# A change to a kernel

A Trainium2 kernel in Tile for eight cores. Each change is traced through the code before it is run; then its result is given, and at the end why.

## The inputs

From the reference program:

~~~python
kernel_name = 'mk_flamingo_gated_d1_seqx_r8_21f7b5'
~~~

The reference program's inputs, by name, type and shape, before any split over the cores:

~~~text
x: bfloat16 [64, 64, 256]
ctx_2048: bfloat16 [64, 64, 256]
g_xattn: bfloat16 [1]
g_ffn: bfloat16 [1]
L0_xattn_Wq: bfloat16 [256, 256]
L0_xattn_Wk: bfloat16 [256, 256]
L0_xattn_Wv: bfloat16 [256, 256]
L0_ffn_w_gate: bfloat16 [1024, 256]
L0_ffn_w_up: bfloat16 [1024, 256]
L0_ffn_w_down: bfloat16 [256, 1024]
~~~

## The kernel

This version passes the check below.

~~~python
import ml_dtypes
import numpy as np
from concourse import mybir
from concourse.kernels.custom_comms.operand import get_peer_info
from concourse.libnrt import ArmIdentity
BF = mybir.dt.bfloat16
F32 = mybir.dt.float32
ALU = mybir.AluOpType
ACT = mybir.ActivationFunctionType
CORES = ("core_a", "core_b", "hbm")
N_ARMS = 128
def input_shard_spec():
    return {
        "x": (CORES, None, None),
        "ctx_2048": (CORES, None, None),
        "L0_ffn_w_gate": (CORES, None),
        "L0_ffn_w_up": (CORES, None),
        "L0_ffn_w_down": (None, CORES),
    }
def _constants():
    p = np.arange(128)
    ones8 = ((p[:, None] // 8) == (np.arange(32)[None, :] % 16)) * 0.125
    back = (np.arange(128)[:, None] % 32) == (p[None, :] // 8)
    mean = np.full((128, 128), 1.0 / 256)
    cdiag = np.eye(128) - 1.0 / 256
    coff = np.full((128, 128), -1.0 / 256)
    masks = np.zeros((128, 4))
    for j in range(4):
        masks[:, j] = ((p // 8) % 4) == j
    return np.concatenate([np.eye(128), back, mean, cdiag, coff, ones8, masks], axis=1).astype(ml_dtypes.bfloat16)
def kernel(tc, ins, outs):
    nc = tc.nc
    x_in, c_in, out = ins["x"], ins["ctx_2048"], outs[0]
    groups = [list(range(8))]
    pa_of = {ArmIdentity(k, n=N_ARMS).logical: ArmIdentity(k, n=N_ARMS).pa for k in range(N_ARMS)}
    with (
        tc.sbuf_pool(name="const", bufs=1) as cp,
        tc.sbuf_pool(name="work", bufs=1) as wp,
        tc.psum_pool(name="psA", bufs=2) as psA,
        tc.psum_pool(name="psB", bufs=4) as psB,
    ):
        def bigps(name):
            return psA.tile([128, 2, 512], F32, tag="A", name=name)
        def ps(shape, dt, name):
            return psB.tile(shape, dt, tag="B", name=name)
        wall = wp.tile([128, 8, 768], BF, name="wall")
        recv = wp.tile([128, 8, 4, 256], BF, name="recv")
        with tc.collective(replica_groups=groups, shared_outs=[wall[:], recv[:]], sems=4) as cc:
            x = wp.tile([128, 4, 256], BF, name="x")
            ctx = wp.tile([128, 4, 256], BF, name="ctx")
            wq = wp.tile([128, 2, 256], BF, name="wq")
            wk = wp.tile([128, 2, 256], BF, name="wk")
            wv = wp.tile([128, 2, 256], BF, name="wv")
            wgu = wp.tile([128, 2, 256], BF, name="wgu")
            wd = wp.tile([128, 2, 128], BF, name="wd")
            cons = cp.tile([128, 5 * 128 + 36], BF, name="cons")
            gg = cp.tile([128, 2], BF, name="gg")
            table = nc.inline_tensor(_constants(), name="own_consts")
            xr = x_in[:, :, :].rearrange("(t b) n d -> (b n) t d", b=2)
            cr = c_in[:, :, :].rearrange("(t b) n d -> (b n) t d", b=2)
            nc.sync.dma_start(x[:], xr)
            nc.scalar.dma_start(cons[:], table[:])
            nc.sync.dma_start(ctx[:], cr)
            nc.scalar.dma_start(wk[:], ins["L0_xattn_Wk"][:, :].rearrange("(o p) i -> p o i", p=128))
            nc.sync.dma_start(wq[:], ins["L0_xattn_Wq"][:, :].rearrange("(o p) i -> p o i", p=128))
            nc.scalar.dma_start(wv[:], ins["L0_xattn_Wv"][:, :].rearrange("(o p) i -> p o i", p=128))
            nc.sync.dma_start(gg[:, 0:1], ins["g_xattn"][None, :].to_broadcast([128, 1]))
            nc.sync.dma_start(gg[:, 1:2], ins["g_ffn"][None, :].to_broadcast([128, 1]))
            nc.sync.dma_start(wgu[:, 0, :], ins["L0_ffn_w_gate"][:, :])
            nc.sync.dma_start(wgu[:, 1, :], ins["L0_ffn_w_up"][:, :])
            nc.sync.dma_start(wd[:], ins["L0_ffn_w_down"][:, :].rearrange("(o p) i -> p o i", p=128))
            ident = cons[:, 0:128]
            back = cons[:, 128:256]
            meanm = cons[:, 256:384]
            cdiag = cons[:, 384:512]
            coff = cons[:, 512:640]
            ones8 = cons[:, 640:672]
            masks = cp.tile([128, 4], F32, name="masks")
            nc.gpsimd.tensor_copy(masks[:], cons[:, 672:676])
            tg = cp.tile([128, 2], F32, name="tg")
            nc.scalar.preload_act_table_set("natural_log_exp_and_others")
            eps = cp.tile([128, 2], F32, name="eps")
            nc.gpsimd.memset(eps[:, 0:1], 1e-6)
            nc.gpsimd.memset(eps[:, 1:2], 1e-5)
            vb = wp.tile([128, 4, 16, 2, 9], BF, name="vb")
            nc.gpsimd.memset(vb[:], 1.0)
            def rsqrt(dst, src, e, tmp):
                nc.scalar.activation(tmp, src, ACT.Ln, bias=eps[:, e : e + 1])
                nc.scalar.activation(dst, tmp, ACT.Exp, scale=-0.5)
            st = wp.tile([128, 4, 6], F32, name="st")
            mv = wp.tile([128, 4, 2], F32, name="mv")
            rs1 = wp.tile([128, 4], F32, name="rs1")
            xn = wp.tile([128, 4, 256], BF, name="xn")
            def ln1(hf):
                ts = range(hf * 2, hf * 2 + 2)
                for t in ts:
                    nc.vector.bn_stats(st[:, t, :], x[:, t, :])
                for t in ts:
                    nc.vector.bn_aggr(mv[:, t, :], st[:, t, :])
                hs = slice(hf * 2, hf * 2 + 2)
                rsqrt(rs1[:, hs], mv[:, hs, 1], 1, rs1[:, hs])
                for t in ts:
                    nc.vector.tensor_scalar(xn[:, t, :], x[:, t, :], mv[:, t, 0:1], rs1[:, t : t + 1], ALU.subtract, ALU.mult)
            def transpose_to(dst_copy, blocks, name):
                pt = ps([128, 1024], BF, name)
                for i, b in enumerate(blocks):
                    nc.tensor.transpose(pt[:, i * 128 : (i + 1) * 128], b, ident)
                dst_copy(pt[:, : len(blocks) * 128])
            cT = wp.tile([128, 2, 512], BF, name="cT")
            xT = wp.tile([128, 2, 512], BF, name="xT")
            wqT = wp.tile([128, 2, 256], BF, name="wqT")
            wkT = wp.tile([128, 2, 2, 256], BF, name="wkT")
            def rows_to_cols(src, dst, hf, name):
                transpose_to(
                    lambda p: nc.vector.tensor_copy(
                        dst[:, :, hf * 256 : (hf + 1) * 256], p.rearrange("p (a b) -> p a b", a=2)),
                    [src[:, t, ib * 128 : (ib + 1) * 128] for ib in range(2) for t in (hf * 2, hf * 2 + 1)], name)
            kn = wp.tile([128, 2, 512], BF, name="kn")
            qn = wp.tile([128, 2, 512], BF, name="qn")
            qm = wp.tile([128, 2, 4, 512], BF, name="qm")
            def qk(hf):
                tk = slice(hf * 256, (hf + 1) * 256)
                kq = bigps("kq")
                sq = wp.tile([128, 2, 512], BF, name="sq", bufs=2)
                ss = ps([128, 256], F32, "ss")
                for which in range(2):
                    rhs = (cT, xT)[which]
                    for ft in range(2):
                        for ib in range(2):
                            w = (wkT[:, ib, 0, :], wqT[:, ib, :])[which]
                            nc.tensor.matmul(
                                kq[:, which, ft * 256 : (ft + 1) * 256], w[:, ft * 128 : (ft + 1) * 128], rhs[:, ib, tk],
                                start=ib == 0, stop=ib == 1)
                    nc.scalar.activation(sq[:, which, :], kq[:, which, :], ACT.Square)
                    for ft in range(2):
                        r0 = which * 64 + ft * 32
                        nc.tensor.matmul(ss[r0 : r0 + 32, :], ones8, sq[:, which, ft * 256 : (ft + 1) * 256],
                                         start=True, stop=True)
                lnq = wp.tile([128, 256], F32, name="lnq", bufs=2)
                rstd = wp.tile([128, 256], BF, name="rstd", bufs=2)
                rsqrt(rstd[:], ss[:], 0, lnq[:])
                for which in (1, 0):
                    rbs = wp.tile([128, 512], BF, name="rbs", bufs=3)
                    for ft in range(2):
                        r0 = which * 64 + ft * 32
                        rb = ps([128, 256], F32, "rb")
                        nc.tensor.matmul(rb[:], back[r0 : r0 + 32, :], rstd[r0 : r0 + 32, :], start=True, stop=True)
                        nc.scalar.copy(rbs[:, ft * 256 : (ft + 1) * 256], rb[:])
                    nc.vector.tensor_tensor(
                        (kn, qn)[which][:, :, tk], kq[:, which, :].rearrange("p (f n) -> p f n", f=2),
                        rbs[:].rearrange("p (f n) -> p f n", f=2), ALU.mult)
                    if which == 1:
                        for j in range(4):
                            nc.vector.tensor_scalar(qm[:, :, j, tk], qn[:, :, tk], masks[:, j : j + 1], None, ALU.mult)
            def values(hf):
                pv = ps([128, 2, 256], F32, "pv")
                for t in range(2):
                    for ib in range(2):
                        c0 = hf * 256 + t * 128
                        nc.tensor.matmul(pv[:, t, :], cT[:, ib, c0 : c0 + 128], wkT[:, ib, 1, :], start=ib == 0, stop=ib == 1)
                for t in range(2):
                    nc.vector.tensor_scalar(
                        vb[:, hf * 2 + t, :, :, 0:8].rearrange("p i f d -> p f i d"),
                        pv[:, t, :].rearrange("p (f i d) -> p f i d", f=2, d=8), tg[:, 0:1], None, ALU.mult)
            ex = wp.tile([128, 4, 4, 4, 2, 64], BF, name="ex")
            on = wp.tile([128, 4, 2, 128], BF, name="on")
            x2 = wp.tile([128, 2, 512], BF, name="x2")
            rec = wp.tile([128, 4, 2, 16], F32, name="rec")
            def scores(t):
                for gg2 in range(2):
                    sp = bigps("s")
                    for gi in range(2):
                        g = gg2 * 2 + gi
                        for ft in range(2):
                            for b in range(2):
                                tok = slice(t * 128 + b * 64, t * 128 + b * 64 + 64)
                                nc.tensor.matmul(
                                    sp[b * 64 : (b + 1) * 64, gi].rearrange("p (j f n) -> p j f n", j=4, f=2)[:, :, ft, :],
                                    kn[g * 32 : (g + 1) * 32, ft, tok],
                                    qm[g * 32 : (g + 1) * 32, ft, :, tok],
                                    start=True, stop=True)
                    nc.scalar.activation(
                        ex[:, t, gg2 * 2 : gg2 * 2 + 2].rearrange("p g j f n -> p g (j f n)"), sp[:], ACT.Exp, scale=8.0**-0.5)
            def mix(t):
                po = [ps([128, 16, 18], F32, "po") for _ in range(2)]
                for i in range(16):
                    for b in range(2):
                        sl = slice(b * 64, (b + 1) * 64)
                        nc.tensor.matmul(
                            po[b][:, i, :], ex[sl, t, i // 4, i % 4].rearrange("p f n -> p (f n)"),
                            vb[sl, t, i].rearrange("p f d -> p (f d)"), start=True, stop=True)
                for b in range(2):
                    for ft in range(2):
                        sl = slice(ft * 64, (ft + 1) * 64)
                        rc = rec[sl, t, b, :]
                        nc.vector.reciprocal(rc, po[b][sl, :, ft * 9 + 8])
                        nc.vector.tensor_tensor(
                            on[sl, t, b, :].rearrange("p (i d) -> p i d", d=8), po[b][sl, :, ft * 9 : ft * 9 + 8],
                            rc.unsqueeze(2).to_broadcast([64, 16, 8]), ALU.mult)
            def residual(t):
                px = ps([128, 2, 128], F32, "px")
                for ft in range(2):
                    nc.tensor.matmul(px[:, ft, :], x[:, t, ft * 128 : (ft + 1) * 128], ident,
                                     start=ft == 0, stop=False, skip_group_check=True)
                for b in range(2):
                    nc.tensor.matmul(
                        px[:, :, b * 64 : (b + 1) * 64], on[:, t, b, :], ident.rearrange("p (h n) -> p h n", h=2),
                        start=False, stop=b == 1, skip_group_check=True)
                nc.vector.tensor_copy(x2[:, :, t * 128 : (t + 1) * 128], px[:])
            xn2 = wp.tile([128, 2, 512], BF, name="xn2")
            hid = wp.tile([128, 8, 512], BF, name="hid")
            res = wp.tile([128, 4, 256], BF, name="res")
            def ln2(hf):
                tk = slice(hf * 256, (hf + 1) * 256)
                pc = ps([128, 2, 256], F32, "pc")
                for o in range(2):
                    for i in range(2):
                        nc.tensor.matmul(pc[:, o, :], cdiag if o == i else coff, x2[:, i, tk],
                                         start=i == 0 and o == 0, stop=i == 1, skip_group_check=True)
                sq = wp.tile([128, 2, 256], BF, name="sq2", bufs=2)
                nc.scalar.activation(sq[:], pc[:], ACT.Square)
                pvv = ps([128, 256], F32, "pvv")
                for i in range(2):
                    nc.tensor.matmul(pvv[:], meanm, sq[:, i, :], start=i == 0, stop=i == 1)
                r2 = wp.tile([128, 256], F32, name="r2", bufs=2)
                rsqrt(r2[:], pvv[:], 1, r2[:])
                nc.vector.tensor_tensor(xn2[:, :, tk], pc[:], r2[:].unsqueeze(1).to_broadcast([128, 2, 256]), ALU.mult)
            def ffn_hidden(hf):
                tk = slice(hf * 256, (hf + 1) * 256)
                for hb in range(4):
                    gu = bigps("gu")
                    for wi in range(2):
                        for k in range(2):
                            for ib in range(2):
                                c0 = wi * 256 + ib * 128
                                nc.tensor.matmul(gu[:, wi, k * 256 : (k + 1) * 256], wall[:, hb * 2 + k, c0 : c0 + 128],
                                                 xn2[:, ib, tk], start=ib == 0, stop=ib == 1)
                    sl = wp.tile([128, 2, 256], BF, name="sl", bufs=3)
                    nc.scalar.activation(sl[:], gu[:, 0, :].rearrange("p (k n) -> p k n", k=2), ACT.Silu)
                    nc.vector.tensor_tensor(hid[:, hb * 2 : hb * 2 + 2, tk], gu[:, 1, :].rearrange("p (k n) -> p k n", k=2),
                                            sl[:], ALU.mult)
            def ffn_out(tt):
                po = ps([128, 256], F32, "pd")
                tk = slice(tt * 128, (tt + 1) * 128)
                for ft in range(2):
                    nc.tensor.matmul(po[:, ft * 128 : (ft + 1) * 128], x2[:, ft, tk], ident,
                                     start=ft == 0, stop=False, skip_group_check=True)
                for o in range(8):
                    nc.tensor.matmul(po[:], hid[:, o, tk], wall[:, o, 512:768], start=False, stop=o == 7, skip_group_check=True)
                nc.vector.tensor_copy(res[:, tt, :], po[:])
            orr = out[:, :, :].rearrange("(r t b) n d -> (b n) r t d", r=8, b=2)
            first = [True]
            def send(sem, tiles):
                hs = slice(tiles[0], tiles[-1] + 1)
                for arm in tc.SwitchCoreId([mybir.EngineType.Pool, mybir.EngineType.SP], n=N_ARMS):
                    rank = arm.logical % 8
                    if rank != 0:
                        peer = get_peer_info(arm.pa, pa_of[arm.logical - rank])
                        cc.remote_dma(
                            recv[:, rank, hs, :], res[:, hs, :], remote_sem=cc.sems[sem],
                            pid=peer.peer_pid, routing_id=peer.peer_routing_id, dma_engine_mask=peer.peer_dma_mask)
                    else:
                        total = sum(
                            bin(get_peer_info(pa_of[arm.logical + r], arm.pa).peer_dma_mask).count("1") for r in range(1, 8))
                        cc.wait_inc(cc.sems[sem], total, acquire=[recv[:, :, hs, :]])
                        nc.sync.dma_start(orr[:, 0, hs, :], res[:, hs, :])
                        for t in tiles:
                            nc.sync.dma_start(orr[:, 1:8, t, :], recv[:, 1:8, t, :])
            ln1(0)
            for wi, w in enumerate((wk, wv)):
                transpose_to(
                    lambda p, wi=wi: nc.scalar.copy(
                        wkT[:, :, :, wi * 128 : (wi + 1) * 128],
                        p.rearrange("p (i f two) -> p i two f", i=2, two=2)),
                    [w[:, ob, ib * 128 : (ib + 1) * 128] for ib in range(2) for ob in range(2)], "tw")
            rows_to_cols(ctx, cT, 0, "tc")
            rows_to_cols(xn, xT, 0, "tx")
            transpose_to(
                lambda p: nc.scalar.copy(wqT[:], p.rearrange("p (a b) -> p a b", a=2)),
                [wq[:, ob, ib * 128 : (ib + 1) * 128] for ib in range(2) for ob in range(2)], "twq")
            nc.scalar.activation(tg[:], gg[:], ACT.Exp, scale=2.0)
            nc.vector.tensor_scalar(tg[:], tg[:], 1.0, None, ALU.add)
            nc.vector.reciprocal(tg[:], tg[:])
            nc.vector.tensor_scalar(tg[:], tg[:], -2.0, 1.0, ALU.mult, ALU.add)
            qk(0)
            values(0)
            mine = wp.tile([128, 768], BF, name="mine")
            pt = ps([128, 1024], BF, "tffn")
            for wi in range(2):
                for ib in range(2):
                    nc.tensor.transpose(pt[:, (wi * 2 + ib) * 128 : (wi * 2 + ib + 1) * 128],
                                        wgu[:, wi, ib * 128 : (ib + 1) * 128], ident)
            for o in range(2):
                nc.tensor.transpose(pt[:, (4 + o) * 128 : (5 + o) * 128], wd[:, o, :], ident)
            nc.scalar.copy(mine[:, 0:512], pt[:, 0:512])
            nc.scalar.activation(mine[:, 512:768], pt[:, 512:768], ACT.Copy, scale=tg[:, 1:2])
            cc.remote_dma_broadcast_einops(wall[:], mine[:], remote_sem=cc.sems[0], repeat="R p f -> S p R f")
            cc.wait_inc(cc.sems[0], 16, acquire=[wall[:]])
            ln1(1)
            rows_to_cols(ctx, cT, 1, "tc")
            rows_to_cols(xn, xT, 1, "tx")
            scores(0)
            qk(1)
            values(1)
            mix(0)
            scores(1)
            residual(0)
            mix(1)
            residual(1)
            scores(2)
            ln2(0)
            mix(2)
            scores(3)
            residual(2)
            mix(3)
            residual(3)
            ln2(1)
            ffn_hidden(0)
            ffn_out(0)
            ffn_out(1)
            send(1, [0, 1])
            ffn_hidden(1)
            ffn_out(2)
            send(2, [2])
            ffn_out(3)
            send(3, [3])
~~~

## The check

Each version is built for the chip and then run in the instruction-level simulator with its race detector on. The run must end, and the outputs must be finite and agree with the reference within bounds. A version can fail by a data race, a semaphore race, a deadlock, NaN or inf, wrong values, a read of memory that it has not written, or a refusal by the build. The simulator fills memory that was never written with NaN and refuses most reads of bytes that still belong to an earlier tile. Tile gives a tile its slot at its first write; tiles of one tag take their slots in the order in which the code first writes them, while other ready work may be reordered; a deadlock over slots is found when the kernel is built.

## Change 1, to the kernel above

~~~diff
--- before.py
+++ after.py
@@ -21,13 +21,8 @@
     p = np.arange(128)
     ones8 = ((p[:, None] // 8) == (np.arange(32)[None, :] % 16)) * 0.125
     back = (np.arange(128)[:, None] % 32) == (p[None, :] // 8)
-    mean = np.full((128, 128), 1.0 / 256)
-    cdiag = np.eye(128) - 1.0 / 256
-    coff = np.full((128, 128), -1.0 / 256)
-    masks = np.zeros((128, 4))
-    for j in range(4):
-        masks[:, j] = ((p // 8) % 4) == j
-    return np.concatenate([np.eye(128), back, mean, cdiag, coff, ones8, masks], axis=1).astype(ml_dtypes.bfloat16)
+    masks = ((p[:, None] // 8) % 4) == np.arange(4)[None, :]
+    return np.concatenate([np.eye(128), back, ones8, masks], axis=1).astype(ml_dtypes.bfloat16)
 def kernel(tc, ins, outs):
     nc = tc.nc
     x_in, c_in, out = ins["x"], ins["ctx_2048"], outs[0]
@@ -49,21 +44,22 @@
             x = wp.tile([128, 4, 256], BF, name="x")
             ctx = wp.tile([128, 4, 256], BF, name="ctx")
             wq = wp.tile([128, 2, 256], BF, name="wq")
-            wk = wp.tile([128, 2, 256], BF, name="wk")
-            wv = wp.tile([128, 2, 256], BF, name="wv")
+            wkv = wp.tile([128, 2, 2, 256], BF, name="wkv")
             wgu = wp.tile([128, 2, 256], BF, name="wgu")
             wd = wp.tile([128, 2, 128], BF, name="wd")
-            cons = cp.tile([128, 5 * 128 + 36], BF, name="cons")
+            cons = cp.tile([128, 292], BF, name="cons")
             gg = cp.tile([128, 2], BF, name="gg")
             table = nc.inline_tensor(_constants(), name="own_consts")
             xr = x_in[:, :, :].rearrange("(t b) n d -> (b n) t d", b=2)
             cr = c_in[:, :, :].rearrange("(t b) n d -> (b n) t d", b=2)
-            nc.sync.dma_start(x[:], xr)
+            nc.sync.dma_start(x[:, 0:2, :], xr[:, 0:2, :])
             nc.scalar.dma_start(cons[:], table[:])
-            nc.sync.dma_start(ctx[:], cr)
-            nc.scalar.dma_start(wk[:], ins["L0_xattn_Wk"][:, :].rearrange("(o p) i -> p o i", p=128))
-            nc.sync.dma_start(wq[:], ins["L0_xattn_Wq"][:, :].rearrange("(o p) i -> p o i", p=128))
-            nc.scalar.dma_start(wv[:], ins["L0_xattn_Wv"][:, :].rearrange("(o p) i -> p o i", p=128))
+            nc.sync.dma_start(wkv[:, 0], ins["L0_xattn_Wk"][:, :].rearrange("(p two) i -> p two i", two=2))
+            nc.scalar.dma_start(wkv[:, 1], ins["L0_xattn_Wv"][:, :].rearrange("(p two) i -> p two i", two=2))
+            nc.sync.dma_start(ctx[:, 0:2, :], cr[:, 0:2, :])
+            nc.scalar.dma_start(wq[:], ins["L0_xattn_Wq"][:, :].rearrange("(o p) i -> p o i", p=128))
+            nc.sync.dma_start(x[:, 2:4, :], xr[:, 2:4, :])
+            nc.sync.dma_start(ctx[:, 2:4, :], cr[:, 2:4, :])
             nc.sync.dma_start(gg[:, 0:1], ins["g_xattn"][None, :].to_broadcast([128, 1]))
             nc.sync.dma_start(gg[:, 1:2], ins["g_ffn"][None, :].to_broadcast([128, 1]))
             nc.sync.dma_start(wgu[:, 0, :], ins["L0_ffn_w_gate"][:, :])
@@ -71,19 +67,18 @@
             nc.sync.dma_start(wd[:], ins["L0_ffn_w_down"][:, :].rearrange("(o p) i -> p o i", p=128))
             ident = cons[:, 0:128]
             back = cons[:, 128:256]
-            meanm = cons[:, 256:384]
-            cdiag = cons[:, 384:512]
-            coff = cons[:, 512:640]
-            ones8 = cons[:, 640:672]
+            ones8 = cons[:, 256:288]
             masks = cp.tile([128, 4], F32, name="masks")
-            nc.gpsimd.tensor_copy(masks[:], cons[:, 672:676])
             tg = cp.tile([128, 2], F32, name="tg")
-            nc.scalar.preload_act_table_set("natural_log_exp_and_others")
             eps = cp.tile([128, 2], F32, name="eps")
+            neghalf = cp.tile([128, 1], F32, name="neghalf")
+            nc.gpsimd.memset(neghalf[:], -0.5)
             nc.gpsimd.memset(eps[:, 0:1], 1e-6)
             nc.gpsimd.memset(eps[:, 1:2], 1e-5)
-            vb = wp.tile([128, 4, 16, 2, 9], BF, name="vb")
+            vb = wp.tile([128, 4, 32, 9], BF, name="vb")
             nc.gpsimd.memset(vb[:], 1.0)
+            nc.gpsimd.tensor_copy(masks[:], cons[:, 288:292])
+            nc.scalar.preload_act_table_set("natural_log_exp_and_others")
             def rsqrt(dst, src, e, tmp):
                 nc.scalar.activation(tmp, src, ACT.Ln, bias=eps[:, e : e + 1])
                 nc.scalar.activation(dst, tmp, ACT.Exp, scale=-0.5)
@@ -91,15 +86,15 @@
             mv = wp.tile([128, 4, 2], F32, name="mv")
             rs1 = wp.tile([128, 4], F32, name="rs1")
             xn = wp.tile([128, 4, 256], BF, name="xn")
-            def ln1(hf):
-                ts = range(hf * 2, hf * 2 + 2)
-                for t in ts:
+            def ln1_stats(hf):
+                for t in (hf * 2, hf * 2 + 1):
                     nc.vector.bn_stats(st[:, t, :], x[:, t, :])
-                for t in ts:
+                for t in (hf * 2, hf * 2 + 1):
                     nc.vector.bn_aggr(mv[:, t, :], st[:, t, :])
                 hs = slice(hf * 2, hf * 2 + 2)
                 rsqrt(rs1[:, hs], mv[:, hs, 1], 1, rs1[:, hs])
-                for t in ts:
+            def ln1_apply(hf):
+                for t in (hf * 2, hf * 2 + 1):
                     nc.vector.tensor_scalar(xn[:, t, :], x[:, t, :], mv[:, t, 0:1], rs1[:, t : t + 1], ALU.subtract, ALU.mult)
             def transpose_to(dst_copy, blocks, name):
                 pt = ps([128, 1024], BF, name)
@@ -109,145 +104,153 @@
             cT = wp.tile([128, 2, 512], BF, name="cT")
             xT = wp.tile([128, 2, 512], BF, name="xT")
             wqT = wp.tile([128, 2, 256], BF, name="wqT")
-            wkT = wp.tile([128, 2, 2, 256], BF, name="wkT")
+            wkT = wp.tile([128, 2, 256], BF, name="wkT")
+            wvT = wp.tile([128, 2, 256], BF, name="wvT")
             def rows_to_cols(src, dst, hf, name):
                 transpose_to(
                     lambda p: nc.vector.tensor_copy(
                         dst[:, :, hf * 256 : (hf + 1) * 256], p.rearrange("p (a b) -> p a b", a=2)),
                     [src[:, t, ib * 128 : (ib + 1) * 128] for ib in range(2) for t in (hf * 2, hf * 2 + 1)], name)
+            def weight_T(dst, src, name):
+                transpose_to(
+                    lambda p: nc.scalar.copy(dst[:], p.rearrange("p (a b) -> p a b", a=2)),
+                    [src(ob)[:, ib * 128 : (ib + 1) * 128] for ib in range(2) for ob in range(2)], name)
             kn = wp.tile([128, 2, 512], BF, name="kn")
             qn = wp.tile([128, 2, 512], BF, name="qn")
             qm = wp.tile([128, 2, 4, 512], BF, name="qm")
-            def qk(hf):
+            H = [dict() for _ in range(2)]
+            def proj(hf, which):
                 tk = slice(hf * 256, (hf + 1) * 256)
-                kq = bigps("kq")
-                sq = wp.tile([128, 2, 512], BF, name="sq", bufs=2)
-                ss = ps([128, 256], F32, "ss")
-                for which in range(2):
-                    rhs = (cT, xT)[which]
-                    for ft in range(2):
-                        for ib in range(2):
-                            w = (wkT[:, ib, 0, :], wqT[:, ib, :])[which]
-                            nc.tensor.matmul(
-                                kq[:, which, ft * 256 : (ft + 1) * 256], w[:, ft * 128 : (ft + 1) * 128], rhs[:, ib, tk],
-                                start=ib == 0, stop=ib == 1)
-                    nc.scalar.activation(sq[:, which, :], kq[:, which, :], ACT.Square)
-                    for ft in range(2):
-                        r0 = which * 64 + ft * 32
-                        nc.tensor.matmul(ss[r0 : r0 + 32, :], ones8, sq[:, which, ft * 256 : (ft + 1) * 256],
-                                         start=True, stop=True)
+                h = H[hf]
+                if "kq" not in h:
+                    h["kq"] = bigps("kq")
+                    h["sq"] = wp.tile([128, 2, 512], BF, name="sq", bufs=2)
+                kq, sq = h["kq"], h["sq"]
+                rhs, w = ((cT, wkT), (xT, wqT))[which]
+                for ft in range(2):
+                    for ib in range(2):
+                        nc.tensor.matmul(
+                            kq[:, which, ft * 256 : (ft + 1) * 256], w[:, ib, ft * 128 : (ft + 1) * 128], rhs[:, ib, tk],
+                            start=ib == 0, stop=ib == 1)
+                nc.scalar.activation(sq[:, which, :], kq[:, which, :], ACT.Square)
+            def headsums(hf, which):
+                h = H[hf]
+                if "ss" not in h:
+                    h["ss"] = ps([128, 256], F32, "ss")
+                for ft in range(2):
+                    r0 = which * 64 + ft * 32
+                    nc.tensor.matmul(h["ss"][r0 : r0 + 32, :], ones8, h["sq"][:, which, ft * 256 : (ft + 1) * 256],
+                                     start=True, stop=True)
+            def headrstd(hf):
+                h = H[hf]
                 lnq = wp.tile([128, 256], F32, name="lnq", bufs=2)
-                rstd = wp.tile([128, 256], BF, name="rstd", bufs=2)
-                rsqrt(rstd[:], ss[:], 0, lnq[:])
-                for which in (1, 0):
-                    rbs = wp.tile([128, 512], BF, name="rbs", bufs=3)
-                    for ft in range(2):
-                        r0 = which * 64 + ft * 32
-                        rb = ps([128, 256], F32, "rb")
-                        nc.tensor.matmul(rb[:], back[r0 : r0 + 32, :], rstd[r0 : r0 + 32, :], start=True, stop=True)
-                        nc.scalar.copy(rbs[:, ft * 256 : (ft + 1) * 256], rb[:])
-                    nc.vector.tensor_tensor(
-                        (kn, qn)[which][:, :, tk], kq[:, which, :].rearrange("p (f n) -> p f n", f=2),
-                        rbs[:].rearrange("p (f n) -> p f n", f=2), ALU.mult)
-                    if which == 1:
-                        for j in range(4):
-                            nc.vector.tensor_scalar(qm[:, :, j, tk], qn[:, :, tk], masks[:, j : j + 1], None, ALU.mult)
-            def values(hf):
+                h["rstd"] = wp.tile([128, 256], BF, name="rstd", bufs=2)
+                rsqrt(h["rstd"][:], h["ss"][:], 0, lnq[:])
+            def normalise(hf, which):
+                h = H[hf]
+                tk = slice(hf * 256, (hf + 1) * 256)
+                rb = ps([128, 512], F32, "rb")
+                for ft in range(2):
+                    r0 = which * 64 + ft * 32
+                    nc.tensor.matmul(rb[:, ft * 256 : (ft + 1) * 256], back[r0 : r0 + 32, :], h["rstd"][r0 : r0 + 32, :],
+                                     start=True, stop=True)
+                rbs = wp.tile([128, 512], BF, name="rbs", bufs=3)
+                nc.scalar.copy(rbs[:], rb[:])
+                nc.vector.tensor_tensor(
+                    (kn, qn)[which][:, :, tk], h["kq"][:, which, :].rearrange("p (f n) -> p f n", f=2),
+                    rbs[:].rearrange("p (f n) -> p f n", f=2), ALU.mult)
+            def mask(hf, j, eng):
+                tk = slice(hf * 256, (hf + 1) * 256)
+                if eng is nc.scalar:
+                    nc.scalar.activation(qm[:, :, j, tk], qn[:, :, tk], ACT.Copy, scale=masks[:, j : j + 1])
+                else:
+                    eng.tensor_scalar(qm[:, :, j, tk], qn[:, :, tk], masks[:, j : j + 1], None, ALU.mult)
+            def values(hf, eng):
                 pv = ps([128, 2, 256], F32, "pv")
                 for t in range(2):
                     for ib in range(2):
                         c0 = hf * 256 + t * 128
-                        nc.tensor.matmul(pv[:, t, :], cT[:, ib, c0 : c0 + 128], wkT[:, ib, 1, :], start=ib == 0, stop=ib == 1)
+                        nc.tensor.matmul(pv[:, t, :], cT[:, ib, c0 : c0 + 128], wvT[:, ib, :], start=ib == 0, stop=ib == 1)
                 for t in range(2):
-                    nc.vector.tensor_scalar(
-                        vb[:, hf * 2 + t, :, :, 0:8].rearrange("p i f d -> p f i d"),
-                        pv[:, t, :].rearrange("p (f i d) -> p f i d", f=2, d=8), tg[:, 0:1], None, ALU.mult)
+                    dst = vb[:, hf * 2 + t, :, 0:8]
+                    src = pv[:, t, :].rearrange("p (h d) -> p h d", d=8)
+                    if eng is nc.scalar:
+                        nc.scalar.activation(dst, src, ACT.Copy, scale=tg[:, 0:1])
+                    else:
+                        eng.tensor_scalar(dst, src, tg[:, 0:1], None, ALU.mult)
             ex = wp.tile([128, 4, 4, 4, 2, 64], BF, name="ex")
-            on = wp.tile([128, 4, 2, 128], BF, name="on")
-            x2 = wp.tile([128, 2, 512], BF, name="x2")
-            rec = wp.tile([128, 4, 2, 16], F32, name="rec")
-            def scores(t):
-                for gg2 in range(2):
-                    sp = bigps("s")
-                    for gi in range(2):
-                        g = gg2 * 2 + gi
+            on = wp.tile([128, 4, 256], BF, name="on")
+            x2 = wp.tile([128, 4, 256], BF, name="x2")
+            rec = wp.tile([128, 4, 32], F32, name="rec")
+            def scores(t, gg2):
+                sp = bigps("s")
+                for gi in range(2):
+                    g = gg2 * 2 + gi
+                    for ft in range(2):
+                        for b in range(2):
+                            tok = slice(t * 128 + b * 64, t * 128 + b * 64 + 64)
+                            nc.tensor.matmul(
+                                sp[b * 64 : (b + 1) * 64, gi].rearrange("p (j f n) -> p j f n", j=4, f=2)[:, :, ft, :],
+                                kn[g * 32 : (g + 1) * 32, ft, tok],
+                                qm[g * 32 : (g + 1) * 32, ft, :, tok],
+                                start=True, stop=True)
+                nc.scalar.activation(
+                    ex[:, t, gg2 * 2 : gg2 * 2 + 2].rearrange("p g j f n -> p g (j f n)"), sp[:], ACT.Exp, scale=8.0**-0.5)
+            def mix(t):
+                po = ps([128, 32, 9], F32, "po")
+                for g in range(4):
+                    for j in range(4):
                         for ft in range(2):
+                            hd = ft * 16 + g * 4 + j
                             for b in range(2):
-                                tok = slice(t * 128 + b * 64, t * 128 + b * 64 + 64)
-                                nc.tensor.matmul(
-                                    sp[b * 64 : (b + 1) * 64, gi].rearrange("p (j f n) -> p j f n", j=4, f=2)[:, :, ft, :],
-                                    kn[g * 32 : (g + 1) * 32, ft, tok],
-                                    qm[g * 32 : (g + 1) * 32, ft, :, tok],
-                                    start=True, stop=True)
-                    nc.scalar.activation(
-                        ex[:, t, gg2 * 2 : gg2 * 2 + 2].rearrange("p g j f n -> p g (j f n)"), sp[:], ACT.Exp, scale=8.0**-0.5)
-            def mix(t):
-                po = [ps([128, 16, 18], F32, "po") for _ in range(2)]
-                for i in range(16):
-                    for b in range(2):
-                        sl = slice(b * 64, (b + 1) * 64)
-                        nc.tensor.matmul(
-                            po[b][:, i, :], ex[sl, t, i // 4, i % 4].rearrange("p f n -> p (f n)"),
-                            vb[sl, t, i].rearrange("p f d -> p (f d)"), start=True, stop=True)
-                for b in range(2):
-                    for ft in range(2):
-                        sl = slice(ft * 64, (ft + 1) * 64)
-                        rc = rec[sl, t, b, :]
-                        nc.vector.reciprocal(rc, po[b][sl, :, ft * 9 + 8])
-                        nc.vector.tensor_tensor(
-                            on[sl, t, b, :].rearrange("p (i d) -> p i d", d=8), po[b][sl, :, ft * 9 : ft * 9 + 8],
-                            rc.unsqueeze(2).to_broadcast([64, 16, 8]), ALU.mult)
-            def residual(t):
-                px = ps([128, 2, 128], F32, "px")
-                for ft in range(2):
-                    nc.tensor.matmul(px[:, ft, :], x[:, t, ft * 128 : (ft + 1) * 128], ident,
-                                     start=ft == 0, stop=False, skip_group_check=True)
-                for b in range(2):
-                    nc.tensor.matmul(
-                        px[:, :, b * 64 : (b + 1) * 64], on[:, t, b, :], ident.rearrange("p (h n) -> p h n", h=2),
-                        start=False, stop=b == 1, skip_group_check=True)
-                nc.vector.tensor_copy(x2[:, :, t * 128 : (t + 1) * 128], px[:])
+                                sl = slice(b * 64, (b + 1) * 64)
+                                nc.tensor.matmul(po[sl, hd, :], ex[sl, t, g, j, ft, :], vb[sl, t, hd, :], start=True, stop=True)
+                nc.vector.reciprocal(rec[:, t, :], po[:, :, 8])
+                nc.vector.tensor_tensor(
+                    on[:, t, :].rearrange("p (h d) -> p h d", d=8), po[:, :, 0:8],
+                    rec[:, t, :].unsqueeze(2).to_broadcast([128, 32, 8]), ALU.mult)
+                nc.vector.tensor_tensor(x2[:, t, :], on[:, t, :], x[:, t, :], ALU.add)
+            xm = wp.tile([128, 4, 256], BF, name="xm")
             xn2 = wp.tile([128, 2, 512], BF, name="xn2")
             hid = wp.tile([128, 8, 512], BF, name="hid")
             res = wp.tile([128, 4, 256], BF, name="res")
-            def ln2(hf):
+            st2 = wp.tile([128, 4, 6], F32, name="st2")
+            mv2 = wp.tile([128, 4, 2], F32, name="mv2")
+            rs2 = wp.tile([128, 4], F32, name="rs2")
+            def ln2_stats(t):
+                nc.vector.bn_stats(st2[:, t, :], x2[:, t, :])
+                nc.vector.bn_aggr(mv2[:, t, :], st2[:, t, :])
+                nc.vector.tensor_scalar(rs2[:, t : t + 1], mv2[:, t, 1:2], 1e-5, None, ALU.add)
+                nc.gpsimd.tensor_tensor(rs2[:, t : t + 1], rs2[:, t : t + 1], neghalf[:], ALU.pow)
+            def ln2_apply(t, eng):
+                nc.vector.tensor_scalar(xm[:, t, :], x2[:, t, :], mv2[:, t, 0:1], rs2[:, t : t + 1], ALU.subtract, ALU.mult)
+                pt = ps([128, 2, 128], BF, "tm")
+                for ib in range(2):
+                    nc.tensor.transpose(pt[:, ib, :], xm[:, t, ib * 128 : (ib + 1) * 128], ident)
+                dst = xn2[:, :, t * 128 : (t + 1) * 128]
+                if eng is nc.scalar:
+                    nc.scalar.copy(dst, pt[:])
+                else:
+                    eng.tensor_copy(dst, pt[:])
+            def ffn_hidden(hf, hb):
                 tk = slice(hf * 256, (hf + 1) * 256)
-                pc = ps([128, 2, 256], F32, "pc")
-                for o in range(2):
-                    for i in range(2):
-                        nc.tensor.matmul(pc[:, o, :], cdiag if o == i else coff, x2[:, i, tk],
-                                         start=i == 0 and o == 0, stop=i == 1, skip_group_check=True)
-                sq = wp.tile([128, 2, 256], BF, name="sq2", bufs=2)
-                nc.scalar.activation(sq[:], pc[:], ACT.Square)
-                pvv = ps([128, 256], F32, "pvv")
-                for i in range(2):
-                    nc.tensor.matmul(pvv[:], meanm, sq[:, i, :], start=i == 0, stop=i == 1)
-                r2 = wp.tile([128, 256], F32, name="r2", bufs=2)
-                rsqrt(r2[:], pvv[:], 1, r2[:])
-                nc.vector.tensor_tensor(xn2[:, :, tk], pc[:], r2[:].unsqueeze(1).to_broadcast([128, 2, 256]), ALU.mult)
-            def ffn_hidden(hf):
-                tk = slice(hf * 256, (hf + 1) * 256)
-                for hb in range(4):
-                    gu = bigps("gu")
-                    for wi in range(2):
-                        for k in range(2):
-                            for ib in range(2):
-                                c0 = wi * 256 + ib * 128
-                                nc.tensor.matmul(gu[:, wi, k * 256 : (k + 1) * 256], wall[:, hb * 2 + k, c0 : c0 + 128],
-                                                 xn2[:, ib, tk], start=ib == 0, stop=ib == 1)
-                    sl = wp.tile([128, 2, 256], BF, name="sl", bufs=3)
-                    nc.scalar.activation(sl[:], gu[:, 0, :].rearrange("p (k n) -> p k n", k=2), ACT.Silu)
-                    nc.vector.tensor_tensor(hid[:, hb * 2 : hb * 2 + 2, tk], gu[:, 1, :].rearrange("p (k n) -> p k n", k=2),
-                                            sl[:], ALU.mult)
+                gu = bigps("gu")
+                for wi in range(2):
+                    for k in range(2):
+                        for ib in range(2):
+                            c0 = wi * 256 + ib * 128
+                            nc.tensor.matmul(gu[:, wi, k * 256 : (k + 1) * 256], wall[:, hb * 2 + k, c0 : c0 + 128],
+                                             xn2[:, ib, tk], start=ib == 0, stop=ib == 1)
+                sl = wp.tile([128, 2, 256], BF, name="sl", bufs=3)
+                nc.scalar.activation(sl[:], gu[:, 0, :].rearrange("p (k n) -> p k n", k=2), ACT.Silu)
+                nc.vector.tensor_tensor(hid[:, hb * 2 : hb * 2 + 2, tk], gu[:, 1, :].rearrange("p (k n) -> p k n", k=2),
+                                        sl[:], ALU.mult)
             def ffn_out(tt):
                 po = ps([128, 256], F32, "pd")
                 tk = slice(tt * 128, (tt + 1) * 128)
-                for ft in range(2):
-                    nc.tensor.matmul(po[:, ft * 128 : (ft + 1) * 128], x2[:, ft, tk], ident,
-                                     start=ft == 0, stop=False, skip_group_check=True)
                 for o in range(8):
-                    nc.tensor.matmul(po[:], hid[:, o, tk], wall[:, o, 512:768], start=False, stop=o == 7, skip_group_check=True)
-                nc.vector.tensor_copy(res[:, tt, :], po[:])
+                    nc.tensor.matmul(po[:], hid[:, o, tk], wall[:, o, 512:768], start=o == 0, stop=o == 7)
+                nc.vector.tensor_tensor(res[:, tt, :], po[:], x2[:, tt, :], ALU.add)
             orr = out[:, :, :].rearrange("(r t b) n d -> (b n) r t d", r=8, b=2)
             first = [True]
             def send(sem, tiles):
@@ -266,61 +269,88 @@
                         nc.sync.dma_start(orr[:, 0, hs, :], res[:, hs, :])
                         for t in tiles:
                             nc.sync.dma_start(orr[:, 1:8, t, :], recv[:, 1:8, t, :])
-            ln1(0)
-            for wi, w in enumerate((wk, wv)):
-                transpose_to(
-                    lambda p, wi=wi: nc.scalar.copy(
-                        wkT[:, :, :, wi * 128 : (wi + 1) * 128],
-                        p.rearrange("p (i f two) -> p i two f", i=2, two=2)),
-                    [w[:, ob, ib * 128 : (ib + 1) * 128] for ib in range(2) for ob in range(2)], "tw")
-            rows_to_cols(ctx, cT, 0, "tc")
-            rows_to_cols(xn, xT, 0, "tx")
-            transpose_to(
-                lambda p: nc.scalar.copy(wqT[:], p.rearrange("p (a b) -> p a b", a=2)),
-                [wq[:, ob, ib * 128 : (ib + 1) * 128] for ib in range(2) for ob in range(2)], "twq")
-            nc.scalar.activation(tg[:], gg[:], ACT.Exp, scale=2.0)
-            nc.vector.tensor_scalar(tg[:], tg[:], 1.0, None, ALU.add)
-            nc.vector.reciprocal(tg[:], tg[:])
-            nc.vector.tensor_scalar(tg[:], tg[:], -2.0, 1.0, ALU.mult, ALU.add)
-            qk(0)
-            values(0)
-            mine = wp.tile([128, 768], BF, name="mine")
-            pt = ps([128, 1024], BF, "tffn")
-            for wi in range(2):
-                for ib in range(2):
-                    nc.tensor.transpose(pt[:, (wi * 2 + ib) * 128 : (wi * 2 + ib + 1) * 128],
-                                        wgu[:, wi, ib * 128 : (ib + 1) * 128], ident)
-            for o in range(2):
-                nc.tensor.transpose(pt[:, (4 + o) * 128 : (5 + o) * 128], wd[:, o, :], ident)
-            nc.scalar.copy(mine[:, 0:512], pt[:, 0:512])
-            nc.scalar.activation(mine[:, 512:768], pt[:, 512:768], ACT.Copy, scale=tg[:, 1:2])
-            cc.remote_dma_broadcast_einops(wall[:], mine[:], remote_sem=cc.sems[0], repeat="R p f -> S p R f")
-            cc.wait_inc(cc.sems[0], 16, acquire=[wall[:]])
-            ln1(1)
-            rows_to_cols(ctx, cT, 1, "tc")
-            rows_to_cols(xn, xT, 1, "tx")
-            scores(0)
-            qk(1)
-            values(1)
-            mix(0)
-            scores(1)
-            residual(0)
-            mix(1)
-            residual(1)
-            scores(2)
-            ln2(0)
-            mix(2)
-            scores(3)
-            residual(2)
-            mix(3)
-            residual(3)
-            ln2(1)
-            ffn_hidden(0)
-            ffn_out(0)
-            ffn_out(1)
-            send(1, [0, 1])
-            ffn_hidden(1)
-            ffn_out(2)
-            send(2, [2])
-            ffn_out(3)
-            send(3, [3])
+            E = mybir.EngineType
+            with tc.manual_schedule(engines={E.PE, E.Activation, E.DVE}):
+                ln1_stats(0)
+                weight_T(wkT, lambda ob: wkv[:, ob, 0, :], "twk")
+                rows_to_cols(ctx, cT, 0, "tc")
+                ln1_apply(0)
+                weight_T(wqT, lambda ob: wq[:, ob, :], "twq")
+                rows_to_cols(xn, xT, 0, "tx")
+                proj(0, 0)
+                ln1_stats(1)
+                proj(0, 1)
+                headsums(0, 0)
+                ln1_apply(1)
+                headsums(0, 1)
+                headrstd(0)
+                rows_to_cols(ctx, cT, 1, "tc")
+                rows_to_cols(xn, xT, 1, "tx")
+                nc.scalar.activation(tg[:], gg[:], ACT.Exp, scale=2.0)
+                nc.vector.tensor_scalar(tg[:], tg[:], 1.0, None, ALU.add)
+                nc.vector.reciprocal(tg[:], tg[:])
+                nc.vector.tensor_scalar(tg[:], tg[:], -2.0, 1.0, ALU.mult, ALU.add)
+                normalise(0, 1)
+                proj(1, 0)
+                normalise(0, 0)
+                proj(1, 1)
+                mask(0, 0, nc.vector)
+                mask(0, 1, nc.vector)
+                mask(0, 2, nc.scalar)
+                mask(0, 3, nc.vector)
+                headsums(1, 0)
+                weight_T(wvT, lambda ob: wkv[:, ob, 1, :], "twv")
+                headsums(1, 1)
+                headrstd(1)
+                scores(0, 0)
+                values(0, nc.vector)
+                mine = wp.tile([128, 768], BF, name="mine")
+                pt = ps([128, 1024], BF, "tffn")
+                for wi in range(2):
+                    for ib in range(2):
+                        nc.tensor.transpose(pt[:, (wi * 2 + ib) * 128 : (wi * 2 + ib + 1) * 128],
+                                            wgu[:, wi, ib * 128 : (ib + 1) * 128], ident)
+                for o in range(2):
+                    nc.tensor.transpose(pt[:, (4 + o) * 128 : (5 + o) * 128], wd[:, o, :], ident)
+                nc.vector.tensor_copy(mine[:, 0:512], pt[:, 0:512])
+                nc.vector.tensor_scalar(mine[:, 512:768], pt[:, 512:768], tg[:, 1:2], None, ALU.mult)
+                cc.remote_dma_broadcast_einops(wall[:], mine[:], remote_sem=cc.sems[0], repeat="R p f -> S p R f")
+                cc.wait_inc(cc.sems[0], 16, acquire=[wall[:]])
+                normalise(1, 1)
+                normalise(1, 0)
+                scores(0, 1)
+                for j in range(4):
+                    mask(1, j, nc.vector)
+                scores(1, 0)
+                mix(0)
+                scores(1, 1)
+                ln2_stats(0)
+                values(1, nc.vector)
+                scores(2, 0)
+                mix(1)
+                scores(2, 1)
+                ln2_stats(1)
+                ln2_apply(0, nc.vector)
+                ln2_apply(1, nc.vector)
+                scores(3, 0)
+                mix(2)
+                scores(3, 1)
+                ln2_stats(2)
+                mix(3)
+                ln2_apply(2, nc.vector)
+                ln2_stats(3)
+                ffn_hidden(0, 0)
+                ffn_hidden(0, 1)
+                ln2_apply(3, nc.vector)
+                ffn_hidden(0, 2)
+                ffn_hidden(0, 3)
+                ffn_hidden(1, 0)
+                ffn_out(0)
+                ffn_out(1)
+                send(1, [0, 1])
+                for hb in range(1, 4):
+                    ffn_hidden(1, hb)
+                ffn_out(2)
+                send(2, [2])
+                ffn_out(3)
+                send(3, [3])
~~~

### Trace

1. Hunks, in diff order.
 - `_constants`: `mean`, `cdiag`, `coff` go; the table becomes 128+128+32+4 = 292 columns.
 - Loads: `wk`, `wv` become `wkv [128, 2, 2, 256]`; `x` and `ctx` load in halves; the Wk/Wv row order changes.
 - Constants on chip: `ones8` at 256:288, masks at 288:292, new `neghalf`, `vb` reshaped to `[128, 4, 32, 9]`, table preload moved down.
 - `ln1` is split in two; `wkT` is split into `wkT` and `wvT`.
 - `qk` is split into `proj`, `headsums`, `headrstd`, `normalise`, `mask`; `rb` changes from two `[128, 256]` tiles to one `[128, 512]` tile (tag B).
 - `mix` writes one `po [128, 32, 9]` instead of two tiles; `residual` goes.
 - `ln2` becomes bn_stats plus a Pool `pow`, then transposes into tag B.
 - `ffn_out` adds `x2` on the Vector engine.
 - The main order is placed under `tc.manual_schedule` for PE, Activation and DVE.

2. Constants. eye 0:128, back 128:256, ones8 256:288, masks 288:292; the `cons` tile is 292 wide. `masks` is written by `nc.gpsimd.tensor_copy(masks[:], cons[:, 288:292])` after the DMA of `cons`, and read first in `mask(0, 0, ...)`. No reader of `meanm`, `cdiag` or `coff` is left.

3. Weights. Is the new row order equivalent? Before, column o = 2f+two of the transposed Wk went to `wkT[:, ib, two, f]`, and Wv to `wkT[:, ib, two, 128+f]`. Keys used two=0, values two=1. Now `wkv[p, 0, two] = Wk[2p+two]` and `wkv[p, 1, two] = Wv[2p+two]`. `weight_T(wkT, lambda ob: wkv[:, ob, 0, :])` puts even Wk rows at columns 0:128 and even Wv rows at 128:256; `wvT` takes the odd rows. The two layouts agree.

4. Heads. `values` writes head h = f*16+i, from `"p (h d) -> p h d"`. `mix` uses `hd = ft * 16 + g * 4 + j`. For g=0, j=0, ft=0 that is 0; for g=2, j=1, ft=1 it is 25; for g=3, j=3, ft=1 it is 31. `ones8` and `masks` group partitions by p//8, so i = 4g+j as before. Column 8 stays 1.0 from the memset, giving the denominator. The values hold.

5. Tag A, two slots of two banks. First writes: kq0, kq1, s(0,0), s(0,1), s(1,0) and so on. s(0,0) needs kq0 free; its last reader is in `normalise(0, 0)`, earlier on DVE. s(0,1) needs a second slot, either kq1 (last read in `normalise(1, 0)`) or s(0,0) after its Exp. Both precede `scores(0, 1)` in code order, so no cycle forms.

6. Tag B, four one-bank slots. First writes: twk, tc, twq, tx, ss0, tc, tx, rb, rb, ss1, twv, pv, tffn, rb, rb, po and onward. ss0 lives from `headsums(0, 0)` to `headrstd(0)` with no other B tile first written between. ss1 spans only twv. Every other B tile is drained before the next one in code order. Code order is therefore a legal sequential order with slots to spare. The Pool `pow` waits on DVE's `rs2` and on the earlier `wait_inc`, whose senders depend on `mine`. No deadlock follows from the printed lines.

7. `normalise`, by hand. `rb = ps([128, 512], F32, "rb")` is 512*4 = 2048 bytes per partition, exactly one bank. For which=1:
 - ft=0: r0 = 64, stationary `back[64:96, :]`, moving `rstd[64:96, :]`, output `rb[:, 0:256]`.
 - ft=1: r0 = 96, stationary `back[96:128, :]`, moving `rstd[96:128, :]`, output `rb[:, 256:512]`.
 
 For which=0, r0 is 0 and 32. Each matmul has K=32 and M=128, so the row tile is set by the start partition, and all four quadrants of the bank are written. Does anything order the two matmuls?

8. Between them stands no instruction on another engine and no wait; the copy `nc.scalar.copy(rbs[:], rb[:])` comes after both. Both need only `rstd`, which one Exp wrote. The Trainium skill's TensorE page says that matmuls in distinct row groups run concurrently, starting about 4 ns apart, while one of 256 columns streams for over 100 ns. Issue order on PE thus does not separate them. The skill's PSUM page states that two TensorE writes from different row tiles of one tiling mode into one bank × quadrant raise `PSUM_COLLISION`, and that disjoint columns are no defence. Tile gives two TensorE instructions queue order only. The former code had `rb = ps([128, 256], F32, "rb")` inside the ft loop, one bank per row tile. This suspicion stands: a PSUM bank conflict.

9. Does `start=True` on the second also damage data? It clears the bits of the bank, but neither half accumulates further, so only the collision matters.

10. `mix`. `po` is 32*9*4 = 1152 bytes, one bank. b=0 has rows 0:64 and output partitions 0:64; b=1 has rows 64:128 and output partitions 64:128. These are different row tiles in one bank, but in different quadrants. AWS's wording forbids different row tiles in one bank; the measured collision is per bank × quadrant. This is a second, weaker suspicion of the same kind, left open. In `scores`, gi selects the bank, so each bank sees one row tile per tile instance.

11. Remaining places. `ln2_stats`: `rs2` gets var+1e-5 on DVE, then `pow` with `neghalf`, all fp32 in SBUF, so GpSimd touches no PSUM; whether Pool takes `ALU.pow` the Trainium skill does not say. `tensor_tensor` in `ffn_out` has one PSUM input and one SBUF input, which is legal. `x2` is now row-major and is written in `mix` before `ln2_stats(t)`. `ln2_apply(3)` precedes `ffn_hidden(1, 0)`. For t=0 and 1, `ln2_apply` precedes `ffn_hidden(0, 0)`. These close.

12. Weighing. Layouts, slots and semaphores hold up. The merged `rb` tile lets row tiles 64 and 96 (then 0 and 32) write one bank at once, in every call of `normalise`, first in `normalise(0, 1)`. It is met well before `mix`. The forecast is a race report on that bank.

Verdict before the run: it fails with a data race (chance of passing: 9 in 100).

### Result

The version failed with a data race.

~~~text
concourse.bass_interp.WorkerRaceCondition: Worker process crashed during simulation: 1 (exit code 1), 2 (exit code 1), 3 (exit code 1), 4 (exit code 1), 5 (exit code 1), 6 (exit code 1), 7 (exit code 1), 8 (exit code 1)
Worker 1 raised bass_rust.PsumBankConflict: PSUM bank conflict (core 0): PE WRITE(rb_245) and the earlier PE WRITE(rb_245) both use PSUM bank 5, partitions 0-31, and nothing orders them: the earlier instruction is PE instruction #74 and engine PE is only synchronized with PE instructions through #56. PSUM collision: two Tensor Engine matmuls from different row tiles (stationary operands at SBUF partitions 64 and 96, tiling mode 32x128) write the same PSUM bank quadrant (partitions 0-127 and 0-127) without ordering. The PE array runs different row tiles of one tiling mode concurrently; on trn2  [cut]
Prior Instruction I-246 :  PE Matmult wait:S[Activation_88]>=10 out=[dt.float32@rb_245_set:[[512, 128], [1, 256]]] in=[dt.bfloat16@rstd_226_set+16384:[[256, 32], [1, 256]], dt.bfloat16@cons_117_set+18816:[[292, 32], [1, 128]]] start_tensor_calc=True stop_tensor_calc=True tile_size=(32, 128) tile_position=(64, 0) ldweights=False  layer=timed_kernel
Current Instruction I-247 :  PE Matmult out=[dt.float32@rb_245_set+256:[[512, 128], [1, 256]]] in=[dt.bfloat16@rstd_226_set+24576:[[256, 32], [1, 256]], dt.bfloat16@cons_117_set+28160:[[292, 32], [1, 128]]] start_tensor_calc=True stop_tensor_calc=True tile_size=(32, 128) tile_position=(96, 0) ldweights=False  update:S[PE_88]+=2 layer=timed_kernel
Prior Instruction Traceback:
File "kernel.py", line 293, in kernel
normalise(0, 1)
File "kernel.py", line 155, in normalise
nc.tensor.matmul(rb[:, ft * 256 : (ft + 1) * 256], back[r0 : r0 + 32, :], h["rstd"][r0 : r0 + 32, :],
~~~

## Trying a fix

Steps 7 and 8 found this fault: in `normalise(0, 1)`, I-246 (row tile 64) and I-247 (row tile 96) both write `rb_245` in bank 5 unordered. The repair gives each row tile its own `rb` bank. The message is cut after "on trn2".

~~~diff
--- before.py
+++ after.py
@@ -150,11 +150,11 @@
                 h = H[hf]
                 tk = slice(hf * 256, (hf + 1) * 256)
-                rb = ps([128, 512], F32, "rb")
+                rbs = wp.tile([128, 512], BF, name="rbs", bufs=3)
                 for ft in range(2):
                     r0 = which * 64 + ft * 32
-                    nc.tensor.matmul(rb[:, ft * 256 : (ft + 1) * 256], back[r0 : r0 + 32, :], h["rstd"][r0 : r0 + 32, :],
+                    rb = ps([128, 256], F32, "rb")
+                    nc.tensor.matmul(rb[:], back[r0 : r0 + 32, :], h["rstd"][r0 : r0 + 32, :],
                                      start=True, stop=True)
-                rbs = wp.tile([128, 512], BF, name="rbs", bufs=3)
-                nc.scalar.copy(rbs[:], rb[:])
+                    nc.scalar.copy(rbs[:, ft * 256 : (ft + 1) * 256], rb[:])
                 nc.vector.tensor_tensor(
                     (kn, qn)[which][:, :, tk], h["kq"][:, which, :].rearrange("p (f n) -> p f n", f=2),
~~~

Each `rb` now takes its own bank of tag B, and a reused slot waits for the copy that drained it. Every call of `normalise` writes two B tiles instead of one, but each is drained before the next in code order, so four slots suffice. The open risks are `mix`, whose two row tiles share a bank but write different quadrants, and the Pool `pow`. Both look acceptable, so a pass is likely. Chance of passing: 85 in 100.

The patched version passed the check.

The run confirms the cause and the forecast. The patched version passed with `mix` and the Pool `pow` unchanged; it was not run on a chip. The patch cures the fault, since each row tile writes its own `rb` tile. It gives up one part of the change: the merged `rb` tile with its single `nc.scalar.copy(rbs[:], rb[:])`, so each call makes two copies again. The rest of the change stands.

## Why change 1 failed

The rule that decides the case is on the Trainium skill's PSUM page: two TensorE writes from different row tiles of one tiling mode into one bank and quadrant, with nothing to order them, collide, on disjoint columns too. Before the change, a separate `[128, 256]` `rb` tile for each ft protected these lines. A chip would be harmed: the PSUM page measured error 1004 for such writes at 4 or more fp32 columns, and these have 256.

The trace in hindsight. The forecast before the first run was right, and steps 7 and 8 decided it.

Step 6 is false where it says the Pool `pow` waits "on the earlier `wait_inc`": by default that call executes nothing and holds no engine; later accesses of `wall` wait.

Step 8's "Both need only `rstd`" is false: both also read `back` in `cons`.

Step 10's doubt over `mix` is settled for the check: the patched version leaves `mix` as it was and passed, so the checker accepts row tiles 0 and 64 in different quadrants of one bank. Step 11's doubt over `ALU.pow` on Pool is settled for the build and the simulator, because the patched version keeps it and its outputs agreed with the reference within bounds. Neither was run on a chip.

To carry over. When a change merges several PSUM tiles into one bank, list the start partition of each matmul's stationary slice: short contractions at different row tiles of one tiling mode that write a common quadrant of that bank collide, even on disjoint columns, unless the later one waits for the earlier to complete; queue order is no such wait.
